# A change to a kernel

A Trainium2 kernel in raw Bass. Each change is traced through the code before it is run; then its result is given, and at the end why.

## The inputs

The reference program's inputs, by name, type and shape:

~~~text
x: float32 [64, 64, 256]
ctx_2048: float32 [64, 64, 256]
mask_Bx1xSxS2_ff0: float32 [64, 1, 64, 64]
mask_BxS2_ik0: int32 [64, 64]
L0_xattn_Wn: float32 [64, 64]
L0_xattn_bn: float32 [64]
L0_xattn_Wm: float32 [64, 64]
L0_xattn_bm: float32 [64]
L0_xattn_Wl: float32 [64, 64]
L0_xattn_bl: float32 [64]
L0_xattn_Wo: float32 [64, 64]
L0_xattn_bo: float32 [64]
L1_xattn_Wq: float32 [256, 256]
L1_xattn_bq: float32 [256]
L1_xattn_Wk: float32 [256, 64]
L1_xattn_bk: float32 [64]
L1_xattn_Wv: float32 [256, 64]
L1_xattn_bv: float32 [64]
L1_xattn_Wo: float32 [256, 256]
L1_xattn_bo: float32 [256]
L1_xattn_gamma: float32 [256]
L1_xattn_beta: float32 [256]
L2_xattn_q_w: float32 [256, 256]
L2_xattn_q_b: float32 [256]
L2_xattn_kv_w: float32 [256, 512]
L2_xattn_kv_b: float32 [512]
L2_xattn_out_w: float32 [256, 256]
L2_xattn_out_b: float32 [256]
L2_xattn_postnorm_w: float32 [256]
L2_xattn_mlp_w1: float32 [256, 1024]
L2_xattn_mlp_b1: float32 [1024]
L2_xattn_mlp_w2: float32 [1024, 256]
L2_xattn_mlp_b2: float32 [256]
L3_xattn_ln1_w: float32 [256]
L3_xattn_ln1_b: float32 [256]
L3_xattn_ln2_w: float32 [256]
L3_xattn_ln2_b: float32 [256]
L3_xattn_maa_x: float32 [256]
L3_xattn_maa_w1: float32 [256, 160]
L3_xattn_maa_w2: float32 [5, 32, 256]
L3_xattn_maa_stack: float32 [1, 5, 256]
L3_xattn_time_decay: float32 [256]
L3_xattn_td_w1: float32 [256, 64]
L3_xattn_td_w2: float32 [64, 256]
L3_xattn_u: float32 [32, 8, 1]
L3_xattn_Wr: float32 [256, 256]
L3_xattn_Wk: float32 [256, 256]
L3_xattn_Wv: float32 [256, 256]
L3_xattn_Wg: float32 [256, 256]
L3_xattn_Wo: float32 [256, 256]
L3_xattn_gn_w: float32 [256]
L3_xattn_gn_b: float32 [256]
L3_xattn_ffn_maa_k: float32 [256]
L3_xattn_ffn_maa_r: float32 [256]
L3_xattn_Wfk: float32 [256, 256]
L3_xattn_Wfr: float32 [256, 256]
L3_xattn_Wfv: float32 [256, 256]
~~~

## The kernel

This version passes the check below. Parts that the changes do not touch are left out, as marked.

~~~python
from contextlib import ExitStack
import concourse.bass as bass
from concourse import mybir
from concourse.alu_op_type import AluOpType as ALU
F32 = mybir.dt.float32
I32 = mybir.dt.int32
ACT = mybir.ActivationFunctionType
X = mybir.AxisListType.X
B, L, E = 64, 64, 256
NB = 8
NP = NB // 2
GROUPS = B // NB
TOK = NB * L
KT = E // 128
KVH, GQ, HD1 = 8, 4, 8
HD2, KEYS = 16, 2 * L
HPT = 128 // HD2
HID = 4 * E
HS = 8
NMIX, DM, DD = 5, 32, 64
LP = L + 1
SOFT = 6
MASKED = -1.0e30
def _vector_rows():
    rows, at = {}, 0
# ... lines 26 to 29 left out
        rows[name] = (at, n)
        at += n
    return rows, at
def build(nc, a, out):
    with ExitStack() as ctx:
        def sb(name, shape, dt=F32):
            return ctx.enter_context(nc.sbuf_tensor(name, shape, dt))
        sems = {}
        def sig(name):
            if name not in sems:
                sems[name] = ctx.enter_context(nc.semaphore(name))
            return sems[name]
        banks = [ctx.enter_context(nc.psum_tensor(f"bank{i}", [128, 512], F32)) for i in range(8)]
# ... lines 43 to 48 left out
        def fill(pe, ring, tile):
# ... lines 50 to 52 left out
            if n:
                pe.wait_ge(sig(f"bank{b}_free"), n)
            fills[b] = n + 1
            place[tile] = (b, n + 1)
            return banks[b], sig(f"bank{b}_full")
        def take(eng, tile):
            b, n = place[tile]
            eng.wait_ge(sig(f"bank{b}_full"), n)
            return banks[b], sig(f"bank{b}_free")
        def linker(eng, name):
            count = [0]
            def link(ins):
                count[0] += 1
                ins.then_inc(sig(name), 1)
                eng.wait_ge(sig(name), count[0])
# ... lines 68 to 71 left out
        pick = sb("pick", [128, HS, 128])
        kvmask = sb("kvmask", [128, KVH])
# ... lines 74 to 76 left out
        ones2 = sb("ones2", [128, 48])
        ones32 = sb("ones32", [128, 48])
        eps5 = sb("eps5", [128, 1])
        eps6 = sb("eps6", [128, 1])
# ... lines 81 to 86 left out
        wk1 = sb("wk1", [128, KT, KVH * HD1])
        wv1 = sb("wv1", [128, KT, KVH * HD1])
        wo1 = sb("wo1", [128, 2, E])
        wq2 = sb("wq2", [128, KT, E])
        wkv2 = sb("wkv2", [128, KT, 2 * E])
        wo2 = sb("wo2", [128, KT, E])
# ... lines 93 to 99 stand in the diff
        wt = {w: sb(f"t_{w}", [128, KT, E]) for w in SQUARE}
        row1 = sb("row1", [128, E])
        row2 = sb("row2", [128, E])
        row_b2 = sb("row_b2", [128, E])
        row_gamma = sb("row_gamma", [128, E])
# ... lines 105 to 111 stand in the diff
        mv = sb("mv", [128, 2 * NP, 2])
        rstd = sb("rstd", [128, 2 * NP])
        xh = c0
        xr = sb("xr", [128, NP, E])
        early = sb("early", [128, 11264])
        soft_ring = sb("soft_ring", [128, SOFT, 512])
        qring = sb("qring", [128, 2, KT, HPT // 2, L])
        seg_max = sb("seg_max", [128, SOFT, 8])
        vbd = sb("vbd", [128, NB, 4, 48])
# ... lines 121 to 123 left out
        late = sb("late", [128, 10856])
        x3 = sb("x3", [128, NP, E])
        edge = sb("edge", [128, 2, KT, NB])
# ... lines 127 to 145 left out
        soft = soft_ring[:, :, :]
# ... lines 147 to 154 left out
        pT1 = cut(early, 0, 2, 4, 2, GQ, L)
        pT2 = cut(early, 0, 4, 2, KT, 2, 128)
        attended = cut(early, 6144, 2, 2, 2 * L)
        over = cut(early, 6656, 2, 256)
        kT1 = cut(early, 0, NP, L)
        kbd = cut(early, 4096, NP, KVH, L)
        x1T = cut(early, 8192, 2, KT, 2, 2, L)
        q1 = cut(early, 9216, NP, GQ, L)
        k2T = cut(early, 4096, KT, NB, KEYS)
        q2T = cut(early, 7168, KT, NB, L)
        v2 = cut(early, 8192, NB, E // 32, 48)
        v2_flat = v2[:, :, :, :].rearrange("p b h n -> p (b h) n")
        v2_heads = v2_flat.rearrange("p h (s d) -> p h s d", d=HD2)[:, :, 0:3:2, :]
# ... lines 168 to 179 left out
        xf = cut(late, 9280, 2, TOK)
# ... lines 181 to 190 left out
        xcP = cut(late, 0, KT, NB, LP)
# ... lines 192 to 200 left out
        mask1_in = a["mask_Bx1xSxS2_ff0"].rearrange("(n b) o l s -> n (o l) b s", b=NB)
        mask2_in = a["mask_BxS2_ik0"].rearrange("(n b) s -> n b s", b=NB)
        s0_in = a["ctx_2048"].rearrange("b c t -> b (c t)")[:, 2 * E:2 * E + HS * E].rearrange(
            "(n b) (k p j) -> n k p b j", b=NB, k=KT, j=HS)
        LOG_EXP, TANH, GELU = "natural_log_exp_and_others", "exp_and_others", "gelu_apprx_tanh_and_others"
        def load_ahead(act, after, wait_for_context, wait_for_input):
            wait_for_context()
            act.dma_start(c0[:, :, :], c_in[after]).then_inc(sig("c0_in"), 16)
            for rows in (slice(0, 64), slice(64, 128)):
                act.dma_start(mask1[rows, :, :], mask1_in[after]).then_inc(sig("mask1_in"), 16)
            wait_for_input()
            act.dma_start(x0[:, :, :], x_in[after]).then_inc(sig("x0_in"), 16)
        def deviations_ahead(act, link):
            act.wait_ge(sig("stats0_ready"), 1)
            link(nc.scalar.activation(rstd[:, :], mv[:, :, 1], ACT.Ln, bias=eps5[:, :]))
            nc.scalar.activation(rstd[:, :], rstd[:, :], ACT.Exp, scale=-0.5).then_inc(sig("rstd0_ready"), 1)
        def normalize_ahead(dve, link):
# ... lines 218 to 229 left out
            for n in range(2 * NP):
                dst, src = (ch, c0) if n < NP else (xh0, x0)
                nc.vector.tensor_scalar(dst[:, n % NP, :], src[:, n % NP, :], mv[:, n, 0:1], rstd[:, n:n + 1],
                                        ALU.subtract, ALU.mult).then_inc(sig("ahead_ready"), 1)
        new_block()
        with nc.Block() as block:
            @block.gpsimd
            def _(pool):
                link = linker(pool, "pool_step")
# ... lines 239 to 252 stand in the diff
                    up = [[step, shape[0]]] + ([[0, shape[1]]] if len(shape) > 1 else [])
                    link(nc.gpsimd.memset(t, 1.0))
                    link(nc.gpsimd.affine_select(out=t, in_=t, compare_op=ALU.is_ge, fill=0.0, base=0,
                                                 pattern=pattern, channel_multiplier=1))
# ... lines 257 to 259 left out
                band(hmask[:, :], (HPT,), HD2, HD2)
# ... lines 261 to 277 left out
            def _(sp):
                sp.wait_ge(sig("zeroed"), 1)
                for w in conv:
                    for h in range(2):
                        sp.dma_start(conv[w][64 * h:64 * h + 64, 64 * h:64 * h + 64], a[f"L0_xattn_{w}"]).then_inc(sig("conv_in"), 16)
                for row, name in (("bn", "L0_xattn_bn"), ("bm", "L0_xattn_bm"), ("bl", "L0_xattn_bl"),
                                  ("bo", "L0_xattn_bo"), ("bk", "L1_xattn_bk")):
                    r = ROWS[row][0]
                    sp.dma_start(vrows[r:r + 1, :].rearrange("o (h c) -> o h c", h=2),
                                 a[name].rearrange("(o n c) -> o n c", o=1, n=1).broadcast_to([1, 2, 64])).then_inc(sig("rows_in"), 16)
                r = ROWS["bq"][0]
                for h in range(2):
                    sp.dma_start(vrows[r:r + GQ, 64 * h:64 * h + 64].rearrange("g (k d) -> g k d", d=HD1),
                                 a["L1_xattn_bq"].rearrange("(k g d) -> g k d", g=GQ, d=HD1)).then_inc(sig("rows_in"), 16)
                r = ROWS["bv"][0]
                for s in range(2):
                    sp.dma_start(vrows[r:r + 1, :].rearrange("o (j e) -> o j e", e=32)[:, :, 16 * s:16 * s + 16],
                                 a["L1_xattn_bv"].rearrange("(o j e) -> o j e", o=1, e=16)).then_inc(sig("rows_in"), 16)
                with nc.allow_non_contiguous_dma(reason="interleaved biases"):
                    for row, s in (("k_b", 0), ("v_b", 1)):
                        r, n = ROWS[row]
                        sp.dma_start(vrows[r:r + n, :].unsqueeze(2),
                                     a["L2_xattn_kv_b"].rearrange("(n p s) -> s n p", p=128, s=2)[s].unsqueeze(2)).then_inc(sig("rows_in"), 16)
                sp.wait_ge(sig("rows_in"), 16 * (5 + 2 + 2 + 2))
                sp.sem_inc(sig("rows_all"), 1)
                for t, name in ((row1, "L1_xattn_bo"), (row2, "L2_xattn_out_b"), (row_b2, "L2_xattn_mlp_b2"),
                                (row_gamma, "L1_xattn_gamma"), (cut(late, 1536, E), "L1_xattn_beta")):
                    sp.dma_start(t[:, :], a[name].rearrange("(o n) -> o n", o=1).broadcast_to([128, E])).then_inc(sig("spread_in"), 16)
                sp.wait_ge(sig("spread_in"), 80)
                sp.sem_inc(sig("spread_all"), 1)
            @block.scalar
            def _(act):
# ... lines 310 to 315 left out
                act.dma_start(wo2[:, :, :], a["L2_xattn_out_w"].rearrange("(k p) n -> p k n", p=128)).then_inc(sig("plain_in"), 16)
                for t, name in ((cut(late, 512, KT, E), "L1_xattn_Wq"), (wk1, "L1_xattn_Wk"), (wv1, "L1_xattn_Wv"), (wq2, "L2_xattn_q_w"),
                                (wkv2, "L2_xattn_kv_w"), (w1, "L2_xattn_mlp_w1"), (w2, "L2_xattn_mlp_w2"),
                                (maa1, "L3_xattn_maa_w1"), (td1, "L3_xattn_td_w1")):
                    act.dma_start(t[:, :, :], a[name].rearrange("(k p) n -> p k n", p=128)).then_inc(sig("plain_in"), 16)
                for j in range(4):
                    for s in range(2):
                        for k in range(2):
# ... lines 324 to 333 stand in the diff
                act.wait_ge(sig("plain_in"), 16 * (1 + 9 + 16 + 5 + 1))
                act.sem_inc(sig("plain_all"), 1)
            @block.tensor
            def _(pe):
                pe.wait_ge(sig("bands"), 1)
# ... lines 339 to 367 left out
            def _(dve):
# ... lines 369 to 371 left out
                nc.vector.tensor_tensor(kvmask[:, :], block8[:, 0:8, 0], block8[:, 8:16, 0], ALU.add)
                nc.vector.tensor_tensor(hmask4[:, :], hmask[:, 0:HPT // 2], hmask[:, HPT // 2:HPT], ALU.add)
                nc.vector.tensor_copy(ones2[:, 16:32], half[:, :, :].rearrange("p a b -> p (a b)"))
                link(nc.vector.scalar_tensor_tensor(out=center8[:, :], in0=flat8, scalar=-1.0 / HS, in1=ident[:, :], op0=ALU.mult, op1=ALU.add))
                for j in range(HS):
                    nc.vector.tensor_copy(pick[:, j, :].rearrange("p (h j) -> p h j", j=HS)[:, :, j], block8[:, :, j])
                normalize_ahead(dve, link)
                t, free = take(dve, "vec")
                link(nc.vector.tensor_copy(vec[:, :], t[:, 0:128]))
                dve.sem_inc(free, 1)
                for w in ("gn_w", "gn_b"):
                    r = ROWS[w][0]
                    nc.vector.tensor_scalar(vec[:, r:r + 2], vec[:, r:r + 2], 0.5, None, ALU.mult)
                bias = cut(late, 1024, 3, 128)
                for n, col in enumerate((v("bv"), v("v_b", 0), v("v_b", 1))):
                    ins = nc.vector.tensor_copy(bias[:, n, :], col.broadcast_to([128, 128]))
                ins.then_inc(sig("bias_spread"), 1)
                t, free = take(dve, "conv")
# ... lines 390 to 396 left out
                for k in range(KT):
                    nc.vector.tensor_copy(wq1[:, k, :, :].rearrange("p g (h d) -> p h g d", d=HD1),
                                          cut(late, 512, KT, KVH, GQ, HD1)[:, k])
                dve.wait_ge(sig("spread_all"), 1)
                t, free = take(dve, "row1")
                nc.vector.tensor_tensor(row1[:, :], t[:, 0:E], row1[:, :], ALU.add).then_inc(free, 1)
                t, free = take(dve, "row2")
                link(nc.vector.tensor_tensor(row2[:, :], t[:, 0:E], row2[:, :], ALU.add))
                dve.sem_inc(free, 1)
                for t in (row2, row_b2):
                    nc.vector.tensor_tensor(t[:, :], t[:, :], cut(late, 1536, E), ALU.add)
        def clear_all():
            nums = sorted(s.num for s in sems.values())
            with nc.Block() as between:
                @between.gpsimd
                def _(pool):
# ... lines 413 to 425 left out
        for stage in STAGES:
# ... lines 427 to 429 left out
        UNITS = 4 * NP
        A1 = U0 + 6
        A2 = A1 + UNITS + 5
        END = A2 + UNITS + 10
        def unit(i):
            if A1 <= i < A1 + UNITS:
                return i - A1
            return i - A2 + UNITS if A2 <= i < A2 + UNITS else -1
        def pair_of(i):
            return unit(i) // 4 if unit(i) >= 0 and unit(i) % 4 == 0 else -1
        def group_block(now, before, after):
# ... lines 441 to 448 left out
                    while count[0] <= max(due):
                        step()
                return step, rest
            with nc.Block() as block:
# ... lines 453 to 459 stand in the diff
                        for n in range(KT * HS):
                            k, j = n // HS, n % HS
                            sp.wait_ge(sig("vP_ready"), k + 1)
                            if n < 3:
                                sp.wait_ge(sig("tanh_g"), KT)
                            else:
                                sp.wait_ge(sig("kv_done"), n - 2)
                            sp.dma_start(vj[:, n % 3, :], vP[j::HS, k, :, :].rearrange("h b t -> h (b t)").unsqueeze(1).broadcast_to(
                                [16, HS, PT])).then_inc(sig(f"vj{n % 3}_in"), 16)
                        sp.wait_ge(sig("out_ready"), NP)
                        sp.dma_start(out_v[before], thn[:, :, :]).then_inc(sig("stored"), 16)
                        sp.wait_ge(sig("stored"), 16)
                @block.tensor
                def _(pe):
                    mm, tr = nc.tensor.matmul, nc.tensor.transpose
                    def product(tile, cols, terms, ring="turn"):
                        t, full = fill(pe, ring, tile)
                        for n, (lhsT, rhs) in enumerate(terms):
                            ins = mm(t[0:lhsT_cols(lhsT), 0:cols], lhsT, rhs, start=n == 0, stop=n == len(terms) - 1)
                        ins.then_inc(full, 1)
# ... lines 480 to 485 left out
                    def natural(tile, q, lhsT, rhs, ring="turn"):
                        t, full = fill(pe, ring, (tile, q))
                        for p in range(2):
                            for k, r in enumerate(rhs):
                                ins = mm(t[:, E * p:E * p + E], lhsT(2 * q + p, k), r, start=k == 0, stop=k == len(rhs) - 1)
# ... lines 491 to 498 stand in the diff
                        def mixed(n, w):
                            pe.wait_ge(sig("xm_ready"), KT * (n + 1))
                            square(w, lambda k: xm[:, (n + 1) % 2, k, :])
                        def project(w, moving):
# ... lines 503 to 506 left out
                            flip(stage, xh3, "late")
                        elif stage == "maa":
                            pe.wait_ge(sig("x1m_ready"), KT)
                            product("maaA", 512, [(maa1[:, k, 0:128], xm[:, 0, k, :]) for k in range(KT)], "late")
# ... lines 511 to 517 stand in the diff
                            product("td", 512, [(td1[:, k, :], xm[:, 1, k, :]) for k in range(KT)], "late")
# ... lines 519 to 525 stand in the diff
                            mixed(2, "Wv")
                        elif stage == "r":
                            mixed(3, "Wr")
                        elif stage == "g":
                            mixed(4, "Wg")
                        elif stage == "bonus":
                            for k in range(KT):
                                pe.wait_ge(sig("ruk_ready"), k + 1)
                                product((stage, k), 512, [(block8[:, :, :], ruk[:, k, :])], "late")
                        elif stage[0] == "scan":
                            n = stage[1] - 3
                            if 0 <= n < KT * HS:
# ... lines 538 to 540 left out
                                else:
                                    b, c = place["o3", k]
                                    t, full = banks[b], sig(f"bank{b}_full")
                                pe.wait_ge(sig("rs_ready"), n + 1)
                                mm(t[:, :], pick[:, j, :], rs[:, j % 2, :], start=j == 0, stop=j == HS - 1).then_inc(
                                    full if j == HS - 1 else sig("rs_used"), 1)
                        elif stage == "center":
                            for k in range(KT):
                                pe.wait_ge(sig("o3_ready"), k + 1)
                                product((stage, k), 512, [(center8[:, :], ruk[:, k, :])], "late")
                        elif stage == "variance":
                            for k in range(KT):
                                pe.wait_ge(sig("sq_ready"), k + 1)
                                product((stage, k), 512, [(block8[:, :, :], sq[:, k, :])], "late")
# ... lines 555 to 570 left out
                    if now is None:
# ... lines 572 to 574 left out
                    for q in range(2):
                        product(("mm", q), 512, [(conv["Wm"][:, :], ch[:, 2 * q:2 * q + 2, :])])
                    for q in range(2):
                        product(("mn", q), 512, [(conv["Wn"][:, :], xh0[:, 2 * q:2 * q + 2, :])])
# ... lines 579 to 776 left out
                def _(act):
                    link = linker(act, "act_step")
                    af = nc.scalar.activation
# ... lines 780 to 784 left out
                    def rsqrt(dst, src, eps, scale, name):
                        tables(LOG_EXP)
                        link(af(dst, src, ACT.Ln, bias=eps[:, :], scale=scale))
                        af(dst, dst, ACT.Exp, scale=-0.5).then_inc(sig(name), 1)
# ... lines 789 to 795 left out
                    def layer3(stage):
# ... lines 797 to 801 left out
                        elif stage == "turn":
                            for k in range(KT):
                                drain((stage, k), xaP[:, k, :, 1:LP], lambda t: batches(t[:, :]), ACT.Identity, "xaP_ready",
                                      bias=v("ln1_b", k), scale=v("ln1_w", k))
                        elif stage == "maa":
                            tables(TANH, GELU)
                            drain("maaA", xf[:, 0, :], whole, ACT.Tanh, "xf_ready")
                            drain("maaB", xf[0:DM, 1, :], lambda t: t[0:DM, :], ACT.Tanh, "xf_ready")
                        elif stage == "k":
                            for k in range(KT):
                                drain((stage, k), kP[:, k, :, 1:LP], lambda t: batches(t[:, :]), ACT.Identity, "kP_ready")
                        elif stage == "td":
                            tables(TANH, GELU)
                            drain("td", xf[64:64 + DD, 1, :], lambda t: t[0:DD, :], ACT.Tanh, "td_ready")
                        elif stage == "decay":
# ... lines 817 to 819 left out
                            for k in range(KT):
                                af(wP[:, k, :, 1:LP], wP[:, k, :, 1:LP], ACT.Exp, scale=-1.0).then_inc(sig("wP_ready"), 1)
                        elif stage == "v":
                            for k in range(KT):
                                drain((stage, k), vP[:, k, :, 1:LP], lambda t: batches(t[:, :]), ACT.Identity, "vP_ready")
                        elif stage == "r":
                            for k in range(KT):
                                drain((stage, k), rT[:, k, :], whole, ACT.Identity, "rT_ready")
# ... lines 828 to 835 left out
                        elif stage == "center":
                            for k in range(KT):
                                t, free = take(act, (stage, k))
                                af(ogT[:, k, :], t[:, :], ACT.Identity).then_inc(sig("oc_ready"), 1)
                                link(af(sq[:, k, :], t[:, :], ACT.Square))
                                act.sem_inc(free, 1)
                                act.sem_inc(sig("sq_ready"), 1)
                        elif stage == "variance":
                            tables(LOG_EXP)
                            for k in range(KT):
                                drain((stage, k), rgn[:, k, :], whole, ACT.Ln, "var_read", bias=eps5[:, :], scale=1.0 / HS)
                            for k in range(KT):
                                af(rgn[:, k, :], rgn[:, k, :], ACT.Exp, scale=-0.5).then_inc(sig("rgn_ready"), 1)
# ... lines 849 to 851 left out
                        elif stage == "turn 2":
                            for k in range(KT):
                                drain((stage, k), xcP[:, k, :, 1:LP], lambda t: batches(t[:, :]), ACT.Identity, "xcP_ready",
                                      bias=v("ln2_b", k), scale=v("ln2_w", k))
                        elif stage == "ffn k":
                            for k in range(KT):
                                drain((stage, k), kkT[:, k, :], whole, ACT.Relu, "fk_read")
                            for k in range(KT):
                                af(kkT[:, k, :], kkT[:, k, :], ACT.Square).then_inc(sig("kk_ready"), 1)
                        elif stage == "ffn r":
                            tables(TANH, GELU)
                            for q in range(2):
                                drain((stage, q), thn[:, 2 * q:2 * q + 2, :], lambda t: t[:, :].rearrange("p (n e) -> p n e", n=2),
                                      ACT.Tanh, "thn_ready", scale=0.5)
                    step, rest = beside(layer3)
                    tables(LOG_EXP)
                    if now is None:
                        rest()
                        return
                    for q in range(2):
                        t, free = take(act, ("mm", q))
                        link(af(mm0[:, 2 * q:2 * q + 2, :].rearrange("p n t -> p (n t)"), t[:, :], ACT.Identity, bias=v("bm")))
# ... lines 874 to 878 left out
                    for k in range(KT):
                        drain(("cT", k), hT[:, k, :, 0, :], lambda t: batches(t[:, :]), ACT.Identity, "cT_ready")
                    step()
                    def exps0(u):
                        tables(LOG_EXP, TANH)
                        t, free = take(act, ("s0", u))
                        act.wait_ge(sig("nmax0_ready"), u + 1)
                        if u >= SOFT:
                            act.wait_ge(sig("pT0_ready"), u - SOFT + 1)
                        for b in range(2):
                            ins = af(soft[:, u % SOFT, 256 * b:256 * b + 256], t[:, 256 * b:256 * b + 256], ACT.Exp,
                                     bias=nmax0[:, u, b:b + 1], accum_out=den0[:, u, b:b + 1])
                        link(ins)
                        act.sem_inc(free, 1)
                        act.sem_inc(sig("exp0"), 1)
                    def exps(u):
# ... lines 895 to 900 stand in the diff
                            g = 2 * (u // 2 % 2)
                            ins = af(pT1[:, (u // 4) % 2, :, u % 2, g:g + 2, :], t[:, :].rearrange("p (j g l) -> p j g l", j=4, g=2), ACT.Identity)
                        else:
                            ins = af(pT2[:, (u // 2) % 4, u % 2].rearrange("p h j l -> p (h j l)"), t[:, :], ACT.Identity)
                        ins.then_inc(sig("pT_ready"), 1)
                        act.wait_ge(sig("pT_ready"), u + 1)
                        act.sem_inc(free, 1)
                    def totals(c):
                        tables(LOG_EXP)
                        t, _ = take(act, ("attended", c))
                        if c >= 2:
                            act.wait_ge(sig("at_ready"), c - 1)
                        link(af(over[:, c % 2, :], t[:, 0:256], ACT.Ln))
                        af(over[:, c % 2, :], over[:, c % 2, :], ACT.Exp, scale=-1.0).then_inc(sig("over_ready"), 1)
                    def between(i):
                        for h in range(2):
                            r = slice(2 * h, 2 * h + 2)
                            if i == 4 * h + 11:
                                drain(("x1T", h), x1T[:, h].rearrange("p k n b l -> p (k n b l)"), lambda t: t[:, :], ACT.Identity, "x1T_ready")
                            if i == A1 + 8 * h + 15:
                                act.wait_ge(sig("stats1_ready"), h + 1)
                                rsqrt(rstd[:, r], mv[:, r, 1], eps6, 1.0, "rstd1_ready")
                            if i == A1 + 8 * h + 17:
                                t, free = take(act, ("lT", h))
                                for k in range(KT):
                                    ins = af(hT[:, k, 4 * h:4 * h + 4, 1, :], batches(t[:, 256 * k:256 * k + 256]), ACT.Identity,
                                             bias=v("beta", k), scale=v("gamma", k)).then_inc(sig("lT_ready"), 1)
                                act.wait_ge(sig("lT_ready"), KT * (h + 1))
                                act.sem_inc(free, 1)
                            if i == A1 + 8 * h + 19:
                                for k in range(KT):
                                    drain(("k2", k, h), k2T[:, k, 4 * h:4 * h + 4, :], lambda t: t[:, :].rearrange("p (b n) -> p b n", n=KEYS),
                                          ACT.Identity, "k2_ready", bias=v("k_b", k))
                            if i == A2 + 8 * h + 15:
                                for p in (2 * h, 2 * h + 1):
                                    act.wait_ge(sig("x_added"), NP + p + 1)
                                    link(af(xh[:, p, :], xr[:, p, :], ACT.Square, accum_out=stats[:, p, 0:1]))
                                rsqrt(rstd[:, r], stats[:, r, 0], eps6, 1.0 / E, "rstd2_ready")
                            if i == A2 + 8 * h + 17:
                                t, free = take(act, ("xnT", h))
                                for k in range(KT):
                                    af(xnT[:, h, k, :], t[:, 256 * k:256 * k + 256], ACT.Identity, scale=v("post", k)).then_inc(sig("xnT_ready"), 1)
                                act.wait_ge(sig("xnT_ready"), KT * (h + 1))
                                act.sem_inc(free, 1)
                    for i in range(END):
# ... lines 946 to 951 stand in the diff
                            act.wait_ge(sig("rden0_ready"), i)
                            s = soft[:, (i - 1) % SOFT, 256:512]
                            af(s, s, ACT.Identity, scale=rden0[:, i - 1, 1:2]).then_inc(sig("p0b_ready"), 1)
                        between(i)
                        if pair_of(i - 8) >= 0:
                            totals(pair_of(i - 8))
                        if unit(i) >= 0:
                            exps(unit(i))
# ... lines 960 to 974 left out
                def _(dve):
                    link = linker(dve, "dve_step")
                    tt, ts, stt = nc.vector.tensor_tensor, nc.vector.tensor_scalar, nc.vector.scalar_tensor_tensor
                    def filled(tile):
                        b, n = place[tile]
                        dve.wait_ge(sig(f"bank{b}_full"), n)
                    def batches(ap):
                        return ap.rearrange("p (b l) -> p b l", l=L)
# ... lines 983 to 992 left out
                    def normalize(dst, src, m, r, name):
                        for p in range(NP):
                            ts(dst[:, p, :], src[:, p, :], m[:, p, 0:1], r[:, p:p + 1], ALU.subtract, ALU.mult).then_inc(sig(name), 1)
                    def layer3(stage):
                        def mix(n, f):
                            if n:
                                filled({1: "maaB", 2: "td", 3: ("k", 1), 4: ("v", 1)}[n])
                            for k in range(KT):
                                t, free = take(dve, (stage, k))
                                m = xm[:, (n + 1) % 2, k, :]
                                link(stt(out=m, in0=t[:, :], scalar=v("maa", 2 * f + k), in1=sx[:, k, :], op0=ALU.add, op1=ALU.mult))
                                dve.sem_inc(free, 1)
                                tt(batches(m), batches(m), xaP[:, k, :, 1:LP], ALU.add).then_inc(sig("xm_ready"), 1)
                        def scan(n):
# ... lines 1007 to 1010 left out
                            nc.vector.tensor_tensor_scan(sj[:, n % 2, :], wP[:, k, :, :].rearrange("p b t -> p (b t)"), aj[:, n % 2, :], 0.0,
                                                         ALU.mult, ALU.add).then_inc(sig("sj_ready"), 1)
                        def read(n):
# ... lines 1014 to 1021 left out
                            tt(batches(rs[:, n % 2, :]), batches(rT[:, k, :]),
                               sj[:, n % 2, :].rearrange("p (b t) -> p b t", t=LP)[:, :, 0:L], ALU.mult).then_inc(sig("rs_ready"), 1)
# ... lines 1024 to 1033 left out
                        elif stage == "shift":
                            dve.wait_ge(sig("edge3_ready"), 1)
                            for k in range(KT):
# ... lines 1037 to 1039 left out
                                stt(out=batches(xm[:, 0, k, :]), in0=s, scalar=v("maa_x", k), in1=xaP[:, k, :, 1:LP],
                                    op0=ALU.mult, op1=ALU.add).then_inc(sig("x1m_ready"), 1)
# ... lines 1042 to 1044 left out
                        elif stage == "r u k":
# ... lines 1046 to 1049 left out
                            for k in range(KT):
                                link(stt(out=gg[:, k, :], in0=gg[:, k, :], scalar=1.0, in1=ruk[:, k, :], op0=ALU.add, op1=ALU.mult))
                                stt(out=batches(ruk[:, k, :]), in0=batches(rT[:, k, :]), scalar=v("u", k),
                                    in1=kP[:, k, :, 1:LP], op0=ALU.mult, op1=ALU.mult).then_inc(sig("ruk_ready"), 1)
# ... lines 1054 to 1067 left out
                        elif stage == "gate":
                            for k in range(KT):
# ... lines 1070 to 1073 left out
                                tt(ogT[:, k, :], ogT[:, k, :], gg[:, k, :], ALU.mult).then_inc(sig("ogT_ready"), 1)
# ... lines 1075 to 1084 left out
                        elif stage == "shift 2":
                            dve.wait_ge(sig("edge4_ready"), 1)
                            for k in range(KT):
# ... lines 1088 to 1090 left out
                                for dst, name in ((xk2, "k"), (xr2, "r")):
                                    stt(out=batches(dst[:, k, :]), in0=s, scalar=v(f"ffn_{name}", k), in1=xcP[:, k, :, 1:LP],
                                        op0=ALU.mult, op1=ALU.add).then_inc(sig(f"x{name}2_ready"), 1)
                        elif stage == "ffn v":
                            for q in range(2):
                                t, free = take(dve, (stage, q))
                                dve.wait_ge(sig("thn_ready"), q + 1)
                                th = flat(thn[:, 2 * q:2 * q + 2, :])
                                link(stt(out=th, in0=th, scalar=1.0, in1=t[:, :], op0=ALU.add, op1=ALU.mult))
                                dve.sem_inc(free, 1)
                                stt(out=th, in0=th, scalar=0.5, in1=flat(x4[:, 2 * q:2 * q + 2, :]),
                                    op0=ALU.mult, op1=ALU.add).then_inc(sig("out_ready"), 2)
                    step, rest = beside(layer3)
                    if now is None:
# ... lines 1105 to 1107 left out
                    for q in range(2):
                        t, free = take(dve, ("mn", q))
                        link(ts(flat(mn[:, 2 * q:2 * q + 2, :]), t[:, :], v("bn"), None, ALU.add))
# ... lines 1111 to 1113 left out
                    for q in range(2):
                        t, free = take(dve, ("ml", q))
# ... lines 1116 to 1120 left out
                    def layer0(i):
                        if i < U0:
                            t, _ = take(dve, ("s0", i))
# ... lines 1124 to 1128 left out
                        if 3 <= i < U0 + 3:
                            u = i - 3
                            t, free = take(dve, ("t0", u))
# ... lines 1132 to 1136 left out
                        if i >= 6 and (i - 6) % 2 == 0 and (i - 6) // 2 < NP:
                            p = (i - 6) // 2
                            t, free = take(dve, ("o0", p))
                            link(ts(mo[:, p, :], t[:, 0:E], v("bl"), None, ALU.add))
                            dve.sem_inc(free, 1)
                            dve.sem_inc(sig("mo_ready"), 1)
                        if i >= 8 and (i - 8) % 2 == 0 and (i - 8) // 2 < NP:
                            p = (i - 8) // 2
                            t, free = take(dve, ("x1", p))
                            link(stt(out=x0[:, p, :], in0=t[:, 0:E], scalar=v("bo"), in1=x0[:, p, :], op0=ALU.add, op1=ALU.add))
                            dve.sem_inc(free, 1)
                            dve.sem_inc(sig("x1_ready"), 1)
                    def cuts(u, ap):
                        return ap.rearrange("p (h s) -> p h s", h=KVH if u < UNITS else 4)
                    def masked(u):
                        t, free = take(dve, ("s", u))
                        if u >= SOFT:
# ... lines 1154 to 1165 stand in the diff
                        if b >= 2:
                            filled(("s", UNITS + 2 * b - 3))
                        tt(qring[:, b % 2, :, :, :], q2T[:, :, b, :].unsqueeze(2).broadcast_to([128, KT, HPT // 2, L]),
                           hmask4[:, :].unsqueeze(1).unsqueeze(3).broadcast_to([128, KT, HPT // 2, L]), ALU.mult).then_inc(sig("qring_ready"), 1)
                    def divide(c):
                        t, free = take(dve, ("attended", c))
# ... lines 1172 to 1174 left out
                        link(tt(attended[:, c % 2].rearrange("p g (b l) -> p b g l", b=2), t[:, 256:512].rearrange("p (b g l) -> p b g l", b=2, g=2),
                                over[:, c % 2, :].rearrange("p (b g l) -> p b g l", b=2, g=2), ALU.mult))
                        dve.sem_inc(free, 1)
                        dve.sem_inc(sig("at_ready"), 1)
                    def add(c):
                        t, free = take(dve, ("out", c))
                        p = c % NP
                        dve.wait_ge(sig("xr_ready"), c + 1)
                        link(tt(xr[:, p, :], t[:, 0:E], xr[:, p, :], ALU.add))
                        dve.sem_inc(free, 1)
                        dve.sem_inc(sig("x_added"), 1)
                    def normalized(i):
                        for h in range(2):
                            if i == A1 + 8 * h + 16:
                                dve.wait_ge(sig("rstd1_ready"), h + 1)
                                for p in (2 * h, 2 * h + 1):
                                    ts(xh[:, p, :], xr[:, p, :], mv[:, p, 0:1], rstd[:, p:p + 1], ALU.subtract, ALU.mult).then_inc(sig("xh1_ready"), 1)
                            if i == A2 + 8 * h + 16:
                                dve.wait_ge(sig("rstd2_ready"), h + 1)
                                for p in (2 * h, 2 * h + 1):
                                    ts(xh[:, p, :], xr[:, p, :], rstd[:, p:p + 1], None, ALU.mult).then_inc(sig("xh2_ready"), 1)
                    def between(i):
                        if i == U0 + 2:
                            t, free = take(dve, "k1")
                            link(ts(kT1[:, :, :].rearrange("p n s -> p (n s)"), t[:, 0:256], v("bk"), None, ALU.add))
                            dve.sem_inc(free, 1)
                            dve.sem_inc(sig("kT1_ready"), 1)
                        if i == U0 + 6:
                            t, free = take(dve, "v1")
                            for b in range(2):
                                for h in range(2):
                                    src = t[64 * b:64 * b + 64, 0:256].rearrange("p (n j h d) -> p h n j d", n=NP, h=2, d=HD1)[:, h]
                                    ins = nc.vector.tensor_copy(vbd[64 * h:64 * h + 64, b::2, :, 16 + 8 * h:24 + 8 * h], src)
                            link(ins)
                            dve.sem_inc(free, 1)
                        for h in range(2):
                            r = slice(2 * h, 2 * h + 2)
                            if i == 4 * h + 12:
                                t, free = take(dve, ("q1", h))
                                link(tt(q1[:, r, :, :], t[:, :].rearrange("p (g n l) -> p n g l", g=GQ, n=2),
                                        bq_rows.unsqueeze(1).unsqueeze(3).broadcast_to([128, 2, GQ, L]), ALU.add))
# ... lines 1216 to 1219 left out
                            if i == A1 + 8 * h + 18:
                                t, free = take(dve, ("q2", h))
                                for k in range(KT):
                                    ins = ts(q2T[:, k, 4 * h:4 * h + 4, :], batches(t[:, 256 * k:256 * k + 256]), v("q_b", k), None, ALU.add)
                                link(ins)
                                dve.sem_inc(free, 1)
                            if i == A1 + 8 * h + 20:
                                for p in (2 * h, 2 * h + 1):
                                    t, free = take(dve, ("v2", p))
                                    link(nc.vector.tensor_copy(v2_heads[:, 16 * p:16 * p + 16, :, :], t[:, :].rearrange("p (h s d) -> p h s d", s=2, d=HD2)))
# ... lines 1230 to 1234 left out
                    for i in range(END):
                        layer0(i)
                        if unit(i) >= 0 and unit(i) % 2 == 0:
                            masked(unit(i))
                            masked(unit(i) + 1)
                        if unit(i) >= 0:
                            largest(unit(i))
# ... lines 1242 to 1245 left out
                        if pair_of(i - 11) >= 0:
                            add(pair_of(i - 11))
                        between(i)
                        if A2 <= i < A2 + UNITS - 4 and (i - A2) % 2 == 1:
                            one_query((i - A2) // 2 + 2)
                    for _ in range(HID // 128):
# ... lines 1252 to 1254 left out
                    for q in range(2):
                        t, free = take(dve, ("y2", q))
                        dve.wait_ge(sig("xr3_ready"), NP)
                        link(tt(flat(x3[:, 2 * q:2 * q + 2, :]), t[:, :], flat(xr[:, 2 * q:2 * q + 2, :]), ALU.add))
# ... lines 1259 to 1262 left out
                def _(pool):
                    link = linker(pool, "pool_step")
                    tt, ts = nc.gpsimd.tensor_tensor, nc.gpsimd.tensor_scalar
                    def layer3(stage):
                        def products(n):
# ... lines 1268 to 1274 left out
                            tt(aj[:, n % 2, :], kP[:, k, :, :].rearrange("p b t -> p (b t)"), vj[:, n % 3, :], ALU.mult).then_inc(sig("kv_done"), 1)
                            pool.wait_ge(sig("kv_done"), n + 1)
                            nc.gpsimd.tensor_copy(aj[:, n % 2, :].rearrange("p (b t) -> p b t", t=LP)[:, :, 0], s0[:, k, :, n % HS]).then_inc(sig("aj_ready"), 1)
                        if stage == "turn":
                            for k in range(KT):
                                nc.gpsimd.tensor_copy(xaP[:, k, :, 0], edge[:, 1, k, :])
                                for t in (kP, vP, wP):
# ... lines 1282 to 1289 stand in the diff
                            products(stage[1] + 1)
                        elif stage == "normalize 2":
                            pool.wait_ge(sig("o3_ready"), KT)
                            for k in range(KT):
                                ins = nc.gpsimd.tensor_copy(xcP[:, k, :, 0], edge[:, 0, k, :])
# ... lines 1295 to 1297 left out
                    if now is None:
                        rest()
                        return
                    for _ in range(4):
                        step()
                    def subtract(u):
                        pool.wait_ge(sig("max"), u + 1)
                        segs = KVH if u < UNITS else 4
                        s = soft[:, u % SOFT, :].rearrange("p (h s) -> p h s", h=segs)
                        tt(s, s, seg_max[:, u % SOFT, 0:segs].unsqueeze(2).broadcast_to([128, segs, 512 // segs]),
                           ALU.subtract).then_inc(sig("sub"), 1)
                    for i in range(END):
                        step()
                        if i < U0:
                            pool.wait_ge(sig("rden0_ready"), i + 1)
                            s = soft[:, i % SOFT, 0:256]
                            ts(s, s, rden0[:, i, 0:1], None, ALU.mult).then_inc(sig("p0_ready"), 1)
                        if unit(i) >= 0:
                            subtract(unit(i))
                        for p in range(NP):
                            if i == U0 + 2 + p:
                                pool.wait_ge(sig("kT1_ready"), 1)
                                tt(kbd[:, p, :, :], kT1[:, p, :].unsqueeze(1).broadcast_to([128, KVH, L]),
                                   kvmask[:, :].unsqueeze(2).broadcast_to([128, KVH, L]), ALU.mult).then_inc(sig("kbd_ready"), 1)
                            if i == U0 + 5 + p:
                                pool.wait_ge(sig("x1_ready"), p + 1)
                                tt(xr[:, p, :], x0[:, p, :], row1[:, :], ALU.add).then_inc(sig("xr_ready"), 1)
                            if i == A1 + 8 * (p // 2) + 17:
                                pool.wait_ge(sig("xh1_ready"), p + 1)
                                link(tt(x0[:, p, :], xh[:, p, :], row_gamma[:, :], ALU.mult))
                                tt(xr[:, p, :], x0[:, p, :], row2[:, :], ALU.add).then_inc(sig("xr_ready"), 1)
                            if i == A2 + 8 * (p // 2) + 17:
                                pool.wait_ge(sig("xh2_ready"), p + 1)
                                tt(xr[:, p, :], x0[:, p, :], row_b2[:, :], ALU.add).then_inc(sig("xr3_ready"), 1)
                        if i == A1 + UNITS:
# ... lines 1333 to 1339 stand in the diff
                    rest()
                    pool.wait_ge(sig("xnT_ready"), KT)
                    for s in range(2):
                        ins = nc.gpsimd.tensor_copy(edge[:, s, :, :], hT[:, :, :, 0, s])
                    link(ins)
# ... lines 1345 to 1351 left out
_OUT = (B, L, E)
# ... lines 1353 to 1366 left out
~~~

## The check

Each version is built for the chip and then run in the instruction-level simulator with its race detector on. The run must end, and the outputs must be finite and agree with the reference within bounds. A version can fail by a data race, a semaphore race, a deadlock, NaN or inf, wrong values, a read of memory that it has not written, or a refusal by the build. The simulator fills memory that was never written with NaN and refuses most reads of bytes that still belong to an earlier tile.

## Change 1, to the kernel above

~~~diff
--- before.py
+++ after.py
@@ -93,7 +93,7 @@
         w1 = sb("w1", [128, KT, HID])
         w2 = sb("w2", [128, HID // 128, E])
         maa1 = sb("maa1", [128, KT, NMIX * DM])
-        maa2 = sb("maa2", [128, NMIX, E])
+        maa2 = sb("maa2", [128, 2, E])
         td1 = sb("td1", [128, KT, DD])
         td2 = sb("td2", [128, E])
         SQUARE = ("Wr", "Wk", "Wv", "Wg", "Wo", "Wfk", "Wfr", "Wfv")
@@ -105,7 +105,7 @@
         x0 = sb("x0", [128, NP, E])
         c0 = sb("c0", [128, NP, E])
         mask1 = sb("mask1", [128, NB, L])
-        mask2 = sb("mask2", [128, NB, KEYS])
+        mask2 = sb("mask2", [128, NB, L])
         s0 = sb("s0", [128, KT, NB, HS])
         hT = sb("hT", [128, KT, NB, 2, L])
         stats = sb("stats", [128, 2 * NP, 6])
@@ -239,14 +239,13 @@
                 link(nc.gpsimd.memset(vrows, 0.0))
                 for w in conv.values():
                     nc.gpsimd.memset(w[:, :], 0.0)
-                for t in (maa2, td2, vbd, pick, ones2):
+                for t in (vbd, pick, ones2):
                     nc.gpsimd.memset(t[:, :] if len(t.shape) == 2 else t[tuple([slice(None)] * len(t.shape))], 0.0)
                 nc.gpsimd.memset(eps5[:, :], 1e-5)
-                nc.gpsimd.memset(eps6[:, :], 1e-6)
                 nc.gpsimd.memset(ones32[:, 0:16], 1.0)
                 nc.gpsimd.memset(ones32[:, 16:32], 0.0)
                 nc.gpsimd.memset(ones32[:, 32:48], 1.0)
-                link(nc.gpsimd.memset(mask2[:, :, :], 0.0))
+                link(nc.gpsimd.memset(eps6[:, :], 1e-6))
                 pool.sem_inc(sig("zeroed"), 1)
                 def band(t, shape, step, width):
                     pattern = [[-step, shape[0]]] + ([[0, shape[1]]] if len(shape) > 1 else [])
@@ -324,10 +323,9 @@
                             r = 32 * j + 16 * s + 8 * k
                             act.dma_start(wo1[r:r + 8, :, :], a["L1_xattn_Wo"].rearrange("(k g d) n -> k d g n", g=GQ, d=HD1)[
                                 2 * j + k][:, 2 * s:2 * s + 2, :]).then_inc(sig("plain_in"), 16)
-                act.dma_start(maa2[:, 0, :][0:32], a["L3_xattn_maa_w2"][0]).then_inc(sig("plain_in"), 16)
-                for f in range(1, NMIX):
+                for f in range(NMIX):
                     r = 32 * (f % 4)
-                    act.dma_start(maa2[r:r + 32, f, :], a["L3_xattn_maa_w2"][f]).then_inc(sig("plain_in"), 16)
+                    act.dma_start(maa2[r:r + 32, f // 4, :], a["L3_xattn_maa_w2"][f]).then_inc(sig("plain_in"), 16)
                 act.dma_start(td2[64:64 + DD, :], a["L3_xattn_td_w2"]).then_inc(sig("plain_in"), 16)
                 deviations_ahead(act, link)
                 act.wait_ge(sig("mask1_in"), 32)
@@ -453,7 +451,7 @@
                 @block.sync
                 def _(sp):
                     if now is not None:
-                        sp.dma_start(mask2[:, :, 0:L].bitcast(I32), mask2_in[now].unsqueeze(0).broadcast_to([128, NB, L])).then_inc(sig("mask2_in"), 16)
+                        sp.dma_start(mask2[:, :, :].bitcast(I32), mask2_in[now].unsqueeze(0).broadcast_to([128, NB, L])).then_inc(sig("mask2_in"), 16)
                     if before is not None:
                         for k in range(KT):
                             sp.dma_start(s0[:, k, :, :], s0_in[before][k]).then_inc(sig("s0_in"), 16)
@@ -491,8 +489,9 @@
                         ins.then_inc(full, 1)
                     def layer3(stage):
                         def mix(f):
+                            rows = slice(32 * (f % 4), 32 * (f % 4) + 32)
                             for m in range(KT):
-                                product((stage, m), 512, [(maa2[:, f, 128 * m:128 * m + 128], xf[:, f // 4, :])], "late")
+                                product((stage, m), 512, [(maa2[rows, f // 4, 128 * m:128 * m + 128], xf[rows, f // 4, :])], "late")
                         def square(w, moving):
                             for m in range(KT):
                                 product((stage, m), 512, [(wt[w][:, k, 128 * m:128 * m + 128], moving(k)) for k in range(KT)], "late")
@@ -511,7 +510,6 @@
                             product("maaB", 512, [(maa1[:, k, 128:160], xm[:, 0, k, :]) for k in range(KT)], "late")
                         elif stage[0:3] == "mix":
                             pe.wait_ge(sig("xf_ready"), 2)
-                            pe.wait_ge(sig("xf_zero"), 1)
                             mix(MIXES[int(stage[4])])
                         elif stage == "td":
                             pe.wait_ge(sig("xm_ready"), KT)
@@ -519,7 +517,7 @@
                         elif stage == "decay":
                             pe.wait_ge(sig("td_ready"), 1)
                             for m in range(KT):
-                                product((stage, m), 512, [(td2[:, 128 * m:128 * m + 128], xf[:, 1, :])], "late")
+                                product((stage, m), 512, [(td2[64:64 + DD, 128 * m:128 * m + 128], xf[64:64 + DD, 1, :])], "late")
                         elif stage == "k":
                             mixed(1, "Wk")
                         elif stage == "v":
@@ -895,6 +893,10 @@
                         tables(LOG_EXP, TANH)
                         act.wait_ge(sig("sub"), u + 1)
                         af(soft[:, u % SOFT, :], soft[:, u % SOFT, :], ACT.Exp).then_inc(sig("exp"), 1)
+                    def open_keys(u):
+                        t, _ = take(act, ("s", u))
+                        af(soft[:, u % SOFT, :].rearrange("p (h s) -> p h s", h=4)[:, :, L:KEYS], t[:, :].rearrange("p (h s) -> p h s", h=4)[:, :, L:KEYS],
+                           ACT.Identity, scale=1.0 / HD2).then_inc(sig("open2"), 1)
                     def turned(u):
                         t, free = take(act, ("t", u))
                         if u < UNITS:
@@ -946,6 +948,9 @@
                         step()
                         if unit(i - 3) >= 0:
                             turned(unit(i - 3))
+                        if unit(i) >= UNITS and unit(i) % 2 == 0:
+                            open_keys(unit(i))
+                            open_keys(unit(i) + 1)
                         if i < U0:
                             exps0(i)
                         if 1 <= i < U0 + 1:
@@ -1154,12 +1159,22 @@
                             dve.wait_ge(sig("pT_ready"), u - SOFT + 1)
                         if u == UNITS:
                             dve.wait_ge(sig("mask2_ready"), 1)
-                        mask, segs, n = (mask1[:, 2 * (u // 4) + u % 2, :], KVH, L) if u < UNITS else (mask2[:, (u - UNITS) // 2, :], 4, KEYS)
-                        stt(out=cuts(u, soft[:, u % SOFT, :]), in0=cuts(u, t[:, :]), scalar=HD1 ** -0.5 if u < UNITS else 1.0 / HD2,
-                            in1=mask.unsqueeze(1).broadcast_to([128, segs, n]), op0=ALU.mult, op1=ALU.add).then_inc(free, 1)
+                        if u >= UNITS:
+                            mask = mask2[:, (u - UNITS) // 2, :].unsqueeze(1).broadcast_to([128, 4, L])
+                            stt(out=cuts(u, soft[:, u % SOFT, :])[:, :, 0:L], in0=cuts(u, t[:, :])[:, :, 0:L], scalar=1.0 / HD2, in1=mask,
+                                op0=ALU.mult, op1=ALU.add).then_inc(sig("masked2"), 1)
+                            return
+                        mask = mask1[:, 2 * (u // 4) + u % 2, :].unsqueeze(1).broadcast_to([128, KVH, L])
+                        stt(out=cuts(u, soft[:, u % SOFT, :]), in0=cuts(u, t[:, :]), scalar=HD1 ** -0.5, in1=mask,
+                            op0=ALU.mult, op1=ALU.add).then_inc(free, 1)
                     def largest(u):
                         b, k = place["s", u]
-                        dve.wait_ge(sig(f"bank{b}_free"), k)
+                        if u >= UNITS:
+                            dve.wait_ge(sig("masked2"), u - UNITS + 1)
+                            dve.wait_ge(sig("open2"), u - UNITS + 1)
+                            dve.sem_inc(sig(f"bank{b}_free"), 1)
+                        else:
+                            dve.wait_ge(sig(f"bank{b}_free"), k)
                         nc.vector.tensor_reduce(seg_max[:, u % SOFT, 0:KVH if u < UNITS else 4], cuts(u, soft[:, u % SOFT, :]),
                                                 X, ALU.max).then_inc(sig("max"), 1)
                     def one_query(b):
@@ -1282,8 +1297,6 @@
                                     ins = nc.gpsimd.memset(t[:, k, :, 0], 0.0)
                             link(ins)
                             pool.sem_inc(sig("edge3_ready"), 1)
-                            link(nc.gpsimd.memset(xf[32:64, 1, :], 0.0))
-                            pool.sem_inc(sig("xf_zero"), 1)
                         elif stage == "bonus":
                             products(0)
                         elif stage[0] == "scan" and stage[1] + 1 < KT * HS:
@@ -1333,7 +1346,7 @@
                             nc.gpsimd.memset(v2_flat[:, :, 16:32], 0.0).then_inc(sig("v2_zero"), 1)
                         if i == A1:
                             pool.wait_ge(sig("mask2_in"), 16)
-                            m = mask2[:, :, 0:L]
+                            m = mask2[:, :, :]
                             ts(m, m.bitcast(I32), 0, MASKED, ALU.is_equal, ALU.mult).then_inc(sig("mask2_ready"), 1)
                     for _ in range(2 + HID // 128):
                         step()
~~~

### Trace

1. Hunks in order.
- `maa2` shrinks to `[128, 2, E]`; `mask2` shrinks to `[128, NB, L]`.
- The pool setup drops the memsets of `maa2`, `td2` and `mask2`; the `link` before `zeroed` moves to the `eps6` memset.
- The `maa2` loads go to rows `32 * (f % 4)`, plane `f // 4`, counted on `plain_in`.
- The `mask2` DMA covers the whole tile.
- PE `mix(f)` uses 32-row slices of `maa2` and `xf`; the `xf_zero` wait goes; `decay` uses rows 64:128 of `td2` and `xf`.
- ACT gains `open_keys(u)`: it reads PSUM bank `("s", u)`, writes `soft[:, u % SOFT]` columns `L:KEYS` of four segments and increments `open2`. It is called for even `unit(i) >= UNITS`, for u and u + 1.
- DVE `masked(u)` for u >= UNITS writes columns `0:L` only, increments `masked2` and no longer frees the bank; `largest(u)` waits on `masked2` and `open2`, then frees it.
- The pool drops the `xf[32:64, 1, :]` memset with `xf_zero`, and converts the whole `mask2`.

2. Load counts. The old code issued 1 + 4 DMAs for `maa2`, the new code issues 5, so `16 * (1 + 9 + 16 + 5 + 1)` still matches. f = 0..3 fill plane 0 rows 0:32, 32:64, 64:96 and 96:128; f = 4 fills plane 1 rows 0:32. Plane 1 rows 32:128 stay unwritten.

3. Does `mix` read unwritten bytes? f = 0 reads `maa2[0:32, 0]` and `xf[0:32, 0]`; f = 3 reads rows 96:128 of plane 0; f = 4 reads `maa2[0:32, 1]` and `xf[0:32, 1]`. `drain("maaA", xf[:, 0, :], ...)` and `drain("maaB", xf[0:DM, 1, :], ...)` write those `xf` rows, behind `pe.wait_ge(sig("xf_ready"), 2)`. No slice reaches `xf[32:64, 1]`, so the removed memset and `xf_zero` have no remaining reader among the printed lines. In `decay`, `td2[64:128]` comes from its DMA and `xf[64:128, 1]` from `drain("td", ...)`, guarded by `td_ready`.

4. Are the new matmul operands legal? Both operands start on the same partition: 0, 32, 64 or 96 with K = 32, and 64 with K = 64. The Trainium skill, "TensorE: Matmul & The Clock Gate", lists 0/32/64/96 as the row positions for a tile. Each `product` calls `fill` for its own bank and holds one term, so within a call a single row tile writes the bank; the choice of bank in `fill` (lines 50 to 52) is left out.

5. Setup memsets. `mask2` is now wholly written by the DMA of shape `[128, NB, L]`, then converted after `pool.wait_ge(sig("mask2_in"), 16)`, and DVE waits for `mask2_ready` at u == UNITS. The old columns `L:KEYS` held zeros, so `t * (1 / HD2)` in `open_keys` gives the same values as the old multiply-add. `eps6` is linked before `zeroed` is raised, so its readers are ordered as before.

6. Who reads bank `("s", u)` for u >= 16? NP = 4, so UNITS = 16, and u = 16 falls on i = A2. ACT runs `t, _ = take(act, ("s", u))`, which is only `eng.wait_ge(sig(f"bank{b}_full"), n)`, then reads all 128 partitions, columns 64:128, 192:256, 320:384 and 448:512. DVE runs `take(dve, ("s", u))` in `masked`, the same wait on the same value, then reads columns 0:64, 128:192, 256:320 and 384:448 of all 128 partitions.

7. Is one reader ordered after the other? For u = 16, DVE's `stt` also waits for `pT_ready >= 11` and `mask2_ready >= 1`. `pT_ready` reaches 11 in `turned(10)`, which ACT runs at i = A1 + 13, long before `open_keys(16)` at A2 = A1 + 21. That wait places the DVE read after an old ACT instruction, not after the `open_keys` read. `open_keys` has no wait on `masked2`. The only meeting point is `largest`, which waits for both after they finish. For u = 17 the same holds with `pT_ready >= 12`. For u = 30 and 31 DVE waits for 25 and 26, raised by `turned(24)` and `turned(25)` at A2 + 11 and A2 + 12, before `open_keys(30)` at A2 + 14. Lines 960 to 974 and 1242 to 1245 are left out, and the diff adds no wait there for the new function.

8. Does it matter that both are reads of disjoint columns? The Trainium skill, "PSUM — Partial Sum Buffer", states that a ScalarE read together with a VectorE read in one bank and quadrant raises the collision error, also when the columns are disjoint, and that PSUM is to be guarded by bank rather than by address. Both reads cover all four quadrants of one bank and are released by the same `bank{b}_full` increment. The pair is unordered for each of the 16 units u = 16..31.

9. Does ACT overwrite a `soft` slot still in use? Slot `u % 6` last held unit u − 6. DVE guards its write with `pT_ready >= u - SOFT + 1`. ACT has no such wait, but `turned` ends with `act.wait_ge(sig("pT_ready"), u + 1)`. At i = A2, ACT has finished `turned(15)` (at A1 + 18), which covers units 10 and 11. At A2 + 6, `turned(19)` runs just before `open_keys(22)` and `open_keys(23)`, which need units 16 and 17. At A2 + 14, `turned(27)` covers 24 and 25. ACT is always past the needed value, by the same criterion that DVE uses. The two writes into the slot cover disjoint columns of SBUF.

10. Later readers of `soft`. `largest(16)` waits `masked2 >= 1` and `open2 >= 1`; `largest(31)` waits for 16 and 16; each semaphore has a single incrementing engine and receives 16 increments. `subtract` follows `max`, and `exps` follows `sub`. The bank is freed exactly once per unit by `dve.sem_inc(sig(f"bank{b}_free"), 1)` after both reads, so PE's refill is ordered behind them.

11. Can the new waits form a cycle? At i = A2 + 2m, ACT waits for banks u and u + 1, the same two that DVE takes at that i. `largest(u)` needs `open_keys(u)`, which stands before `exps(u)` in ACT's trip, and `exps(u)` needs `sub`, which needs `max` from `largest(u)`: the order runs forward. The free of bank u + 1 moves from `masked` at trip i to `largest` at trip i + 1. Whether PE needs that bank earlier depends on the PE loop in lines 579 to 776, which is left out.

12. Weighing. Steps 2 to 5, 9 and 10 close on printed lines. Steps 6 to 8 show ACT and DVE reading one PSUM bank and quadrant with only the shared `bank{b}_full` wait and no semaphore between them; the missing order exists on every schedule and is first met at u = 16 of the first group. A hang from the later bank release is only possible and rests on unseen lines, so it ranks second. The forecast is that the build succeeds and the run is stopped by a PSUM bank conflict between `open_keys` and `masked`.

Verdict before the run: it fails with a data race (chance of passing: 14 in 100).

### Result

The version failed with a data race.

~~~text
PsumBankConflict: PSUM bank conflict (core 0): DVE READ(bank0) and the earlier Activation READ(bank0) both use PSUM bank 0, partitions 0-31, and nothing orders them: the earlier instruction is Activation instruction #123 and engine DVE is only synchronized with Activation instructions through #120.
Prior Instruction I-1753 : ACT Activation wait:S[bank0_full]>=13 out=[dt.float32@soft_ring_set+2112:[[3072, 128], [128, 4], [1, 64]]] in=[dt.float32@bank0_set+64:[[512, 128], [128, 4], [1, 64]], 0, 0.0625, 0] func=ActivationFunctionType.Identity  update:S[open2]++1
Current Instruction I-2293 : DVE TensorScalarPtr wait:S[mask2_ready]>=1 out=[dt.float32@soft_ring_set+2048:[[3072, 128], [128, 4], [1, 64]]] in=[dt.float32@bank0_set:[[512, 128], [128, 4], [1, 64]], 0.0625, dt.float32@mask2_set:[[512, 128], [0, 4], [1, 64]]] op0=AluOpType.mult reverse0=False op1=AluOpType.add reverse1=False apply_transpose=False is_tensor_scalar_addr=False is_scalar_tensor_tensor=True is_tensor_tensor_scan=False negate_second_output=False  update:S[masked2]++1
~~~

## Trying a fix

Steps 6 to 8 found this: Activation #123 is `open_keys(16)` on bank0, the DVE instruction is `masked(16)`, and DVE is synchronized only through #120. DVE must wait for `open2` before its read. It is then the bank's last reader and can free it.

~~~diff
--- before.py
+++ after.py
@@ -1161,7 +1161,8 @@
                             dve.wait_ge(sig("mask2_ready"), 1)
                         if u >= UNITS:
+                            dve.wait_ge(sig("open2"), u - UNITS + 1)
                             mask = mask2[:, (u - UNITS) // 2, :].unsqueeze(1).broadcast_to([128, 4, L])
                             stt(out=cuts(u, soft[:, u % SOFT, :])[:, :, 0:L], in0=cuts(u, t[:, :])[:, :, 0:L], scalar=1.0 / HD2, in1=mask,
-                                op0=ALU.mult, op1=ALU.add).then_inc(sig("masked2"), 1)
+                                op0=ALU.mult, op1=ALU.add).then_inc(free, 1)
                             return
                         mask = mask1[:, 2 * (u // 4) + u % 2, :].unsqueeze(1).broadcast_to([128, KVH, L])
@@ -1170,10 +1171,5 @@
                     def largest(u):
                         b, k = place["s", u]
-                        if u >= UNITS:
-                            dve.wait_ge(sig("masked2"), u - UNITS + 1)
-                            dve.wait_ge(sig("open2"), u - UNITS + 1)
-                            dve.sem_inc(sig(f"bank{b}_free"), 1)
-                        else:
-                            dve.wait_ge(sig(f"bank{b}_free"), k)
+                        dve.wait_ge(sig(f"bank{b}_free"), k)
                         nc.vector.tensor_reduce(seg_max[:, u % SOFT, 0:KVH if u < UNITS else 4], cuts(u, soft[:, u % SOFT, :]),
                                                 X, ALU.max).then_inc(sig("max"), 1)
~~~

Each of the 16 DVE reads now follows the ACT read of its bank, and the bank is freed once, on completion of the second read. `largest` still sees both halves. The release returns to `masked`, so the later release weighed in step 11 is gone. The risk left is a cycle: DVE now waits in `masked` for ACT's trip, whose `step()` comes before `open_keys`, and the stage schedule is left out. `largest` already had that dependency, so passing is likely. Chance of passing: 80 in 100.

The patched version passed the check.

The run confirms that the patched version passes in the simulator; it was not run on a chip. The patch cures the fault, because either read had to wait for the other. It gives up the overlap of the two reads and the change's later release of the bank, with `masked2`. The 32-row matmuls and the dropped memsets pass together with it, and no run tested one of them alone.

## Why change 1 failed

The rule that decides the case comes from the Trainium skill, "PSUM — Partial Sum Buffer": two engines may not access one bank and quadrant at once, even when both only read disjoint columns.

Before the change no printed ACT line read the `("s", u)` tile: the `stt` in `masked` covered all columns and freed the bank itself.

A chip would be harmed whenever the two reads overlap: that page reports `PSUM_COLLISION`, status 1004 and wrong data for colliding readers (not run here).

The trace in hindsight. Steps 6 to 8 decided it and hold. The message settles u = 16; the conflict for u = 17 to 31 follows from the code, not from a run. Step 7 leaned on left-out lines holding no ordering wait, which the message settles for u = 16. Step 4 rested on the unseen bank choice in `fill`, and step 11 on the unseen PE loop. The patched version moves the release of the bank back into `masked`, so its pass does not show whether the later release in `largest` could hang.

To carry over. When a change splits the draining of one PSUM bank between ScalarE and VectorE and both touch the same quadrant, check that one read is ordered after the completion of the other, directly or through a chain of waits. A shared wait on the bank being full, disjoint columns, or a later join before the release does not order the two reads.
